# A change to a kernel

A Trainium2 kernel in raw Bass. Each change is traced through the code before it is run; then its result is given, and at the end why.

## The inputs

From the reference program:

~~~python
kernel_name = 'mk_flamingo_gated_d2_seqx_r4_046ee8'
~~~

The reference program's inputs, by name, type and shape:

~~~text
x: float32 [8, 256, 512]
ctx_2048: float32 [8, 256, 512]
g_xattn: float32 [2]
g_ffn: float32 [2]
L0_xattn_wq: float32 [512, 2048]
L0_xattn_wk: float32 [512, 512]
L0_xattn_wv: float32 [512, 512]
L0_xattn_wo: float32 [2048, 512]
L0_xattn_wk_ctx: float32 [512, 512]
L0_xattn_wv_ctx: float32 [512, 512]
L0_xattn_q_norm_w: float32 [128]
L0_xattn_k_norm_w: float32 [128]
L0_ffn_w_gate: float32 [512, 2048]
L0_ffn_w_up: float32 [512, 2048]
L0_ffn_w_down: float32 [2048, 512]
L1_ffn_w1: float32 [2048, 512]
L1_ffn_b1: float32 [2048]
L1_ffn_w2: float32 [512, 2048]
L1_ffn_b2: float32 [512]
~~~

## The kernel

This version passes the check below. Parts that the changes do not touch are left out, as marked.

~~~python
from contextlib import ExitStack
import numpy as np
import concourse.bass as bass
from concourse import mybir
F32 = mybir.dt.float32
F32R = mybir.dt.float32r
BF16 = mybir.dt.bfloat16
I32 = mybir.dt.int32
ALU = mybir.AluOpType
ACT = mybir.ActivationFunctionType
AX_X = mybir.AxisListType.X
P = 128
B, L, D = 8, 256, 512
PAIRS = B // 2
# ... lines 15 to 17 left out
HQ, HKV, HD = 16, 4, 128
GROUP = HQ // HKV
# ... lines 20 to 26 left out
class Counter:
    def __init__(self, sem, per):
        self.sem = sem
        self.per = per
    def start(self, eng):
        eng.sem_inc(self.sem, self.per)
    def at(self, turn, n):
        assert -self.per < n <= self.per
        return self.sem, turn * self.per + (self.per + n)
def wait_apart(eng, steps, turn, n, passed):
    eng.wait_ge(*steps.at(turn, n))
    eng.sem_inc(passed, 1)
# ... lines 39 to 44 left out
def three_passes(pe, out, terms, start=True, stop=True):
    for k, (wh, wl, xh, xl) in enumerate(terms):
# ... lines 47 to 50 left out
class Alloc:
# ... lines 52 to 60 left out
    def counter(self, name, per):
        return Counter(self.sem(name), per)
# ... lines 63 to 92 left out
class LayerNorm:
    def __init__(self, mem, x_arrived, x, spread=1):
# ... lines 95 to 103 left out
        self.passed = mem.sem("ln_passed")
    def statistics(self, dve, turn):
        dve.wait_ge(*self.x_arrived.at(turn, self.x_arrived.per))
        for t in range(TT):
            dve.bn_stats(self.bn[:, t, :], self.x[:, t, :]).then_inc(self.stats.sem, 1)
        for t in range(TT):
            wait_apart(dve, self.stats, turn, TT, self.passed)
# ... lines 111 to 126 left out
def turns(eng, body):
    with eng.Fori(0, PAIRS - 1) as turn:
        body(turn, True)
    body(PAIRS - 1, False)
def tile_steps(eng, step):
    def steps(turn, before, first, last):
        for t in range(first, last):
# ... lines 134 to 139 left out
    with eng.Fori(1, PAIRS) as turn:
        steps(turn, turn - 1, 0, TT)
    steps(PAIRS - 1, None, TT, 2 * TT)
# ... lines 143 to 146 left out
def keys_values(nc, io, c, scr):
    with ExitStack() as ctx:
# ... lines 149 to 154 left out
        weights = WeightSplit(mem, [(io[n].rearrange("(k p) n -> p k n", p=P), whole, w_hi[i][:], w_lo[i][:])
                                    for i, n in enumerate(names)])
# ... lines 157 to 161 left out
        ss = [mem.sb(f"ss{i}", [P, HKV]) for i in range(2)]
        sv = [mem.sb(f"sv{i}", [P, HKV]) for i in range(2)]
        rk = [mem.sb(f"rk{i}", [P, HKV]) for i in range(2)]
# ... lines 165 to 168 left out
        kt = [mem.sb(f"kt{s}", [P, HKV, TOK]) for s in range(SRC)]
        v_hi = [mem.sb(f"v_hi{s}", [P, TT, HKV * HD], F32R) for s in range(SRC)]
        v_lo = [mem.sb(f"v_lo{s}", [P, TT, HKV * HD], F32R) for s in range(SRC)]
# ... lines 172 to 201 left out
        passed = mem.sem("passed")
# ... lines 203 to 211 left out
        def _(sp):
# ... lines 213 to 230 left out
            def body(turn, more):
                if more:
                    sp.wait_ge(*T_full.at(turn, DC))
                    load_cx(turn + 1)
                    sp.wait_ge(*ln.xn_ready.at(turn, TT))
                    load_x(turn + 1)
                sp.wait_ge(*lo_done.at(turn, NB))
                sp.dma_start(scr.xt_hi[turn], t_hi[0][:].bitcast(F32)).then_inc(xt_stored.sem, 16)
                sp.dma_start(scr.xt_lo[turn], t_lo[0][:].bitcast(F32)).then_inc(xt_stored.sem, 16)
                for n in (TT, 2 * TT):
                    s, _ = source(n - 1)
                    wait_apart(sp, kt_done, turn, n, passed)
                    sp.dma_start(scr.k[turn, s], kt[s][:]).then_inc(kv_stored[s].sem, 16)
                    wait_apart(sp, v_done, turn, n, passed)
                    sp.dma_start(scr.v_hi[turn, s], v_hi[s][:].bitcast(F32)).then_inc(kv_stored[s].sem, 16)
                    sp.dma_start(scr.v_lo[turn, s], v_lo[s][:].bitcast(F32)).then_inc(kv_stored[s].sem, 16)
            turns(sp, body)
            for s in (xt_stored, *kv_stored):
                sp.wait_ge(s.sem, s.per * (PAIRS + 1))
        @block.gpsimd
        def _(pool):
# ... lines 252 to 256 left out
            def body(turn, more):
                for i in range(NT):
                    pool.wait_ge(*k_sums.at(turn, 2 * i + 2))
                    pool.wait_ge(*kn_ready.at(turn, i - 1))
                    pool.tensor_tensor(rk[i % 2][:], sv[i % 2][:], c.minus_half[:, 0:HKV],
                                       ALU.pow).then_inc(k_rstd.sem, 1)
                    if more and i == 2:
                        ln.gpsimd(pool, turn + 1, c.minus_half)
            ln.gpsimd(pool, 0, c.minus_half)
            turns(pool, body)
        @block.tensor
        def _(pe):
# ... lines 269 to 278 left out
            def turn_keys(turn, i):
                pe.wait_ge(*kn_ready.at(turn, i + 1))
                pe.wait_ge(*kt_done.at(turn, i - 1))
                for h in range(HKV):
# ... lines 283 to 291 left out
            def body(turn, more):
                for i in range(NT):
                    s, t = source(i)
                    if t == 0:
                        pe.wait_ge(*lo_done.at(turn, DC * (i // TT + 1)))
                    beside = [(turn, DC + 2 * t), (turn, DC + 2 * t + 1)] if s == 1 else \
                        [(turn + 1, 2 * t), (turn + 1, 2 * t + 1)] if more else []
                    if t >= 2:
                        beside = []
                    product(turn, i, wk[s], K[i % 2], k_mul, K_full)
                    for at in beside[:1]:
                        turn_bank(*at)
                    product(turn, i, wv[s], V[i % 2], v_done, V_full)
                    for at in beside[1:]:
                        turn_bank(*at)
                    if i >= 1:
                        turn_keys(turn, i - 1)
                turn_keys(turn, NT - 1)
            for n in range(DC):
                turn_bank(0, n)
            turns(pe, body)
        @block.scalar
        def _(act):
# ... lines 315 to 324 left out
            def keep_keys(turn, i):
                s, t = source(i)
                act.wait_ge(*KT_full.at(turn, i + 1))
                act.activation(kt[s][:, :, t * P:(t + 1) * P], KT[i % 2][:].rearrange("p (h q) -> p h q", h=HKV),
                               ACT.Copy).then_inc(kt_done.sem, 1)
            def body(turn, more):
                for i in range(NT):
                    s, t = source(i)
                    act.wait_ge(*K_full.at(turn, i + 1))
                    act.wait_ge(*k_sums.at(turn, 2 * (i - 2) + 1))
                    act.activation(sq[i % 2][:], K[i % 2][:], ACT.Square).then_inc(sq_done.sem, 1)
                    if t < 2:
                        for n in (2 * t, 2 * t + 1):
                            if s == 1:
                                split_hi(turn, DC + n)
                            elif more:
                                split_hi(turn + 1, n)
                    act.wait_ge(*V_full.at(turn, i + 1))
                    if t == 0:
                        act.wait_ge(*kv_stored[s].at(turn, 0))
                    act.activation(v_hi[s][:, t, :], V[i % 2][:], ACT.Copy).then_inc(v_hi_done.sem, 1)
                    if i >= 1:
                        keep_keys(turn, i - 1)
                keep_keys(turn, NT - 1)
# ... lines 349 to 354 left out
            turns(act, body)
        @block.vector
        def _(dve):
# ... lines 358 to 378 left out
            def body(turn, more):
                for i in range(NT):
                    s, t = source(i)
                    bank, r = K[i % 2][:], i % 2
                    dve.wait_ge(*sq_done.at(turn, i + 1))
                    dve.tensor_reduce(ss[r][:], sq[r][:].rearrange("p (h d) -> p h d", h=HKV), AX_X,
                                      ALU.add).then_inc(k_sums.sem, 1)
                    dve.wait_ge(*k_sums.at(turn, 2 * i + 1))
                    dve.wait_ge(*k_rstd.at(turn, i - 1))
                    dve.tensor_scalar(sv[r][:], ss[r][:], 1.0 / HD, EPS_RMS, ALU.mult, ALU.add).then_inc(k_sums.sem, 1)
                    if s == 0:
                        dve.tensor_tensor(by_head(by_cos[:]), by_head(bank), over_heads(cosw[:, t % 2, :], HKV), ALU.mult)
                        dve.tensor_tensor(by_head(by_sin[:]), halves(bank),
                                          over_heads(sinw[:, t % 2, :], HKV)[:, :, ::-1, :],
                                          ALU.mult).then_inc(k_mul.sem, 1)
                        dve.wait_ge(*k_mul.at(turn, i + 1))
                        dve.tensor_tensor(rotated[:], by_cos[:], by_sin[:], ALU.add).then_inc(k_add.sem, 1)
                        dve.wait_ge(*k_add.at(turn, t + 1))
                        src = rotated
                    else:
                        dve.tensor_tensor(by_cos[:].rearrange("p (h d) -> p h d", h=HKV),
                                          bank.rearrange("p (h d) -> p h d", h=HKV),
                                          kw[:].rearrange("p (a d) -> p a d", a=1).to_broadcast([P, HKV, HD]),
                                          ALU.mult).then_inc(k_mul.sem, 1)
                        dve.wait_ge(*k_mul.at(turn, i + 1))
                        src = by_cos
                    dve.wait_ge(*k_rstd.at(turn, i + 1))
                    dve.wait_ge(*KT_full.at(turn, i - 1))
                    dve.tensor_tensor(kn[r][:].rearrange("p (h d) -> p h d", h=HKV),
                                      src[:].rearrange("p (h d) -> p h d", h=HKV),
                                      rk[r][:].rearrange("p (h a) -> p h a", a=1).to_broadcast([P, HKV, HD]),
                                      ALU.mult).then_inc(kn_ready.sem, 1)
                    dve.wait_ge(*v_hi_done.at(turn, i + 1))
                    dve.tensor_tensor(v_lo[s][:, t, :], V[i % 2][:], v_hi[s][:, t, :].bitcast(F32),
                                      ALU.subtract).then_inc(v_done.sem, 1)
                    if t < 2:
                        for n in (2 * t, 2 * t + 1):
                            if s == 1:
                                split_lo(turn, DC + n)
                            elif more:
                                split_lo(turn + 1, n)
                    if more and i == 2:
                        ln.statistics(dve, turn + 1)
                    if more and i == 3:
                        ln.normalise(dve, turn + 1, T_full.at(turn + 1, 0))
            turns(dve, body)
def attention(nc, io, c, scr):
    with ExitStack() as ctx:
        mem = Alloc(ctx, nc, "at_")
        wq_hi = mem.sb("wq_hi", [P, DC, HQ * HD], F32R)
        wq_lo = mem.sb("wq_lo", [P, DC, HQ * HD], F32R)
# ... lines 430 to 433 left out
        k_ctx = mem.sb("k_ctx", [P, HKV, TOK])
        k_tok = mem.sb("k_tok", [P, HKV, TOK])
        v_hi = [mem.sb(f"v_hi{s}", [P, TT, HKV * HD], F32R) for s in range(2)]
        v_lo = [mem.sb(f"v_lo{s}", [P, TT, HKV * HD], F32R) for s in range(2)]
# ... lines 438 to 443 left out
        UNITS = HKV * 2 * 2
        S_N = UNITS * GROUP
# ... lines 446 to 448 left out
        rsum = mem.sb("rsum", [P, S_N])
        prob = [mem.sb(f"prob{i}", [P, GROUP, 2 * L]) for i in range(2)]
        weights = WeightSplit(mem, [(wq[:, :, g * GW:(g + 1) * GW], whole, wq_hi[:, :, g * GW:(g + 1) * GW],
                                     wq_lo[:, :, g * GW:(g + 1) * GW]) for g in range(HKV)], raw=prob)
        pt_hi = [mem.sb(f"pt_hi{i}", [P, GROUP * P], F32R) for i in range(4)]
        pt_lo = [mem.sb(f"pt_lo{i}", [P, GROUP * P], F32R) for i in range(4)]
        ot = [mem.sb(f"ot{i}", [P, GROUP, L]) for i in range(2)]
        cosw = mem.sb("cosw", [P, L])
        sinw = mem.sb("sinw", [P, L])
        qw = mem.sb("qw", [P, 1])
        mask_f = mem.sb("mask_f", [P, P])
        mask = mem.sb("mask", [P, P], BF16)
        S = [mem.bank(f"S{i}") for i in range(2)]
        PT = [mem.bank(f"PT{i}") for i in range(2)]
        O = mem.bank("O")
        Q = mem.bank("Q")
        R = mem.bank("R")
        units = [(g, b, qb) for g in range(HKV) for b in range(2) for qb in range(2)]
        blocks = [2 + qb + 1 for g, b, qb in units]
        first = [sum(blocks[:u]) for u in range(UNITS)]
        T_N = sum(blocks)
        def ahead(turn, more, u):
            g, i = divmod(u, GROUP)
            if u < UNITS - GROUP:
                return [(turn, GROUP * (g + 1) + i)]
            return [(turn + 1, i)] if more and u < UNITS else []
        xt_arrived = mem.counter("xt_arrived", 32)
        kv_arrived = [mem.counter(f"kv_arrived{g}", 96) for g in range(HKV)]
        Q_full = mem.counter("Q_full", HQ)
        q_sq = mem.counter("q_sq", HQ)
        R_full = mem.counter("R_full", HQ)
        r_read = mem.counter("r_read", HKV)
        r_ready = mem.counter("r_ready", HKV)
        q_mul = mem.counter("q_mul", HQ)
        q_ready = mem.counter("q_ready", HQ)
        S_full = mem.counter("S_full", S_N)
        max_done = mem.counter("max_done", S_N)
        bias_done = mem.counter("bias_done", S_N)
        exp_done = mem.counter("exp_done", S_N)
        rsum_done = mem.counter("rsum_done", S_N // 2)
        normed = mem.counter("normed", S_N)
        PT_full = mem.counter("PT_full", T_N)
        pt_hi_done = mem.counter("pt_hi_done", T_N)
        pt_done = mem.counter("pt_done", T_N)
        PV_done = mem.counter("PV_done", T_N)
        o_done = mem.counter("o_done", UNITS)
        o_stored = [mem.counter(f"o_stored{i}", HKV * 32) for i in range(2)]
        setup = mem.sem("setup")
        passed = mem.sem("passed")
        tables = mem.sem("tables")
        ctx.callback(mem.end)
# ... lines 500 to 506 stand in the diff
            sp.dma_start(qw[:], io["L0_xattn_q_norm_w"].rearrange("(p a) -> p a", a=1)).then_inc(setup, 16)
            sp.dma_start(mask_f[:], io["c_diag_mask"]).then_inc(setup, 16)
            def load_xt(turn):
                sp.dma_start(xt_hi[:].bitcast(F32), scr.xt_hi[turn]).then_inc(xt_arrived.sem, 16)
                sp.dma_start(xt_lo[:].bitcast(F32), scr.xt_lo[turn]).then_inc(xt_arrived.sem, 16)
            weights.load(sp, 0)
            load_xt(0)
            weights.load(sp, 1)
            def load_kv(turn, g):
                own = slice(g * HD, (g + 1) * HD)
                for s, k in ((1, k_ctx), (0, k_tok)):
                    sp.dma_start(k[:, g, :], scr.k[turn, s, :, g, :]).then_inc(kv_arrived[g].sem, 16)
                    for v, dram in ((v_hi[s], scr.v_hi), (v_lo[s], scr.v_lo)):
                        sp.dma_start(v[:, :, own].bitcast(F32), dram[turn, s, :, :, own]).then_inc(kv_arrived[g].sem, 16)
            for n in range(2, HKV):
# ... lines 522 to 533 stand in the diff
                s.start(pool)
            def add(turn, i):
                g, h = divmod(i, GROUP)
                pool.wait_ge(*q_mul.at(turn, i + 1))
                if h == 0:
                    pool.wait_ge(*S_full.at(turn, 16 * (g - 1)))
                pool.tensor_tensor(qt[g % 2][:, h, :], by_cos[i % 2][:], by_sin[i % 2][:],
                                   ALU.add).then_inc(q_ready.sem, 1)
            def factors(turn, g):
                pool.wait_ge(*r_read.at(turn, g + 1))
                pool.wait_ge(*exp_done.at(turn, 16 * (g - 1)))
                pool.tensor_tensor(rq[g % 2][:], qv[:], c.minus_half[:, 0:GROUP * TT],
                                   ALU.pow).then_inc(r_ready.sem, 1)
            def norm(turn, u, h):
                s = GROUP * u + h
                n = blocks[u] * P
                wait_apart(pool, rsum_done, turn, s // 2 + 1, passed)
                pool.tensor_scalar(prob[u % 2][:, h, 0:n], prob[u % 2][:, h, 0:n], rsum[:, s:s + 1], 1.0,
                                   ALU.mult, ALU.mult).then_inc(normed.sem, 1)
            def body(turn, more):
                for u in range(UNITS):
                    for h in range(GROUP):
                        norm(turn, u, h)
                    for t, i in ahead(turn, more, u):
                        if i % GROUP == GROUP - 1:
                            factors(t, i // GROUP)
                        add(t, i)
            for i in range(GROUP):
                add(0, i)
            factors(0, 0)
            turns(pool, body)
        @block.tensor
        def _(pe):
            for s in (Q_full, R_full, S_full, PT_full, PV_done):
                s.start(pe)
            pe.wait_ge(tables, 3)
            def project(turn, i):
                g = i // GROUP
                if i == 0:
                    pe.wait_ge(*xt_arrived.at(turn, 32))
                pe.wait_ge(weights.ready, g + 1)
                pe.wait_ge(*q_mul.at(turn, i))
                pe.wait_ge(*q_sq.at(turn, i))
                own = slice(i * HD, (i + 1) * HD)
                three_passes(pe, Q[:], [(wq_hi[:, k, own], wq_lo[:, k, own], xt_hi[:, k, :], xt_lo[:, k, :])
                                        for k in range(DC)]).then_inc(Q_full.sem, 1)
            def square_sums(turn, i):
                g, h = divmod(i, GROUP)
                pe.wait_ge(*q_sq.at(turn, i + 1))
                if h == 0:
                    pe.wait_ge(*r_read.at(turn, g))
# ... lines 585 to 588 left out
            def scores(turn, u, h):
                g, b, qb = units[u]
                s = GROUP * u + h
                if h == 0 and u % GROUP == 0:
                    pe.wait_ge(*kv_arrived[g].at(turn, 96))
                if u % GROUP == 0:
                    pe.wait_ge(*q_ready.at(turn, GROUP * g + h + 1))
                pe.wait_ge(*exp_done.at(turn, s - 1))
                bank = S[s % 2]
                q = qt[g % 2][:, h, b * L + qb * P:b * L + (qb + 1) * P]
                pe.matmul(bank[:, 0:L], q, k_ctx[:, g, b * L:(b + 1) * L], start=True, stop=True)
                pe.matmul(bank[:, L:L + (qb + 1) * P], q, k_tok[:, g, b * L:b * L + (qb + 1) * P],
                          start=True, stop=False)
                pe.matmul(bank[:, L + qb * P:L + (qb + 1) * P], c.ident_bf[:], mask[:],
                          start=False, stop=True).then_inc(S_full.sem, 1)
            def turn_probs(turn, u, kb):
                e = first[u] + kb
                pe.wait_ge(*pt_done.at(turn, e - 1))
                for h in range(GROUP):
                    if kb == 0:
                        pe.wait_ge(*normed.at(turn, GROUP * u + h + 1))
                    last = pe.transpose(PT[e % 2][:, h * P:(h + 1) * P], prob[u % 2][:, h, kb * P:(kb + 1) * P],
                                        c.ident[:])
                last.then_inc(PT_full.sem, 1)
            def values(turn, u, kb):
                g, b, qb = units[u]
                e = first[u] + kb
                pe.wait_ge(*pt_done.at(turn, e + 1))
                if kb == 0:
                    pe.wait_ge(*o_done.at(turn, u))
                s, at = 1 if kb < 2 else 0, (slice(None), 2 * b + kb % 2, slice(g * HD, (g + 1) * HD))
                three_passes(pe, O[:], [(v_hi[s][at], v_lo[s][at], pt_hi[e % 4][:], pt_lo[e % 4][:])],
                             start=(kb == 0), stop=(kb == blocks[u] - 1)).then_inc(PV_done.sem, 1)
            def body(turn, more):
                for u in range(UNITS + 1):
                    if u < UNITS:
                        scores(turn, u, 0)
                        scores(turn, u, 1)
                    if u >= 2 and blocks[u - 2] == 4:
                        values(turn, u - 2, 2)
                    if u >= 1:
                        turn_probs(turn, u - 1, 0)
                    if u >= 2:
                        values(turn, u - 2, blocks[u - 2] - 1)
                    if u >= 1:
                        turn_probs(turn, u - 1, 1)
                    for at in ahead(turn, more, u):
                        project(*at)
                    for i in range(2):
                        if u < UNITS:
                            scores(turn, u, 2 + i)
                        if u >= 1:
                            values(turn, u - 1, i)
                    if u >= 1:
                        turn_probs(turn, u - 1, 2)
                    for at in ahead(turn, more, u):
                        square_sums(*at)
                    if u >= 1 and blocks[u - 1] == 4:
                        turn_probs(turn, u - 1, 3)
                for kb in range(2, blocks[UNITS - 1]):
                    values(turn, UNITS - 1, kb)
            for i in range(GROUP):
                project(0, i)
                if i >= 1:
                    square_sums(0, i - 1)
            square_sums(0, GROUP - 1)
# ... lines 655 to 661 stand in the diff
                act.wait_ge(*R_full.at(turn, i - 1))
                act.activation(sq[i % 2][:], Q[:], ACT.Square).then_inc(q_sq.sem, 1)
            def exps(turn, u, h):
                g, b, qb = units[u]
                s = GROUP * u + h
                n = blocks[u] * P
                col = h * TT + 2 * b + qb
                act.wait_ge(*bias_done.at(turn, s + 1))
                if h == 0:
                    act.wait_ge(*PT_full.at(turn, first[u - 1] if u else first[UNITS - 1] - T_N))
                act.activation(prob[u % 2][:, h, 0:n], S[s % 2][:, 0:n], ACT.Exp, bias=bias[:, s:s + 1],
                               scale=rq[g % 2][:, col:col + 1], accum_out=sums[:, s:s + 1]).then_inc(exp_done.sem, 1)
            def keep_probs(turn, u, kb):
                e = first[u] + kb
                act.wait_ge(*PT_full.at(turn, e + 1))
                act.wait_ge(*PV_done.at(turn, e - 3))
                act.activation(pt_hi[e % 4][:], PT[e % 2][:], ACT.Copy).then_inc(pt_hi_done.sem, 1)
            def keep_output(turn, u):
                g, b, qb = units[u]
                act.wait_ge(*PV_done.at(turn, first[u] + blocks[u]))
                if qb == 0:
# ... lines 683 to 693 stand in the diff
                        exps(turn, u, 0)
                        exps(turn, u, 1)
                    if u >= 2:
                        keep_output(turn, u - 2)
                    if u >= 1:
                        keep_probs(turn, u - 1, 0)
                        keep_probs(turn, u - 1, 1)
                    for at in ahead(turn, more, u):
                        square(*at)
                    if u < UNITS:
                        exps(turn, u, 2)
                        exps(turn, u, 3)
                    if u >= 1:
                        for kb in range(2, blocks[u - 1]):
                            keep_probs(turn, u - 1, kb)
                keep_output(turn, UNITS - 1)
            for i in range(GROUP):
                weights.split_hi(act, i)
# ... lines 712 to 719 stand in the diff
                s.start(dve)
            dve.wait_ge(setup, 4 * 16)
            dve.tensor_scalar(cosw[:], cosw[:], qw[:, 0:1], None, ALU.mult).then_inc(tables, 1)
            dve.tensor_scalar(sinw[:], sinw[:], qw[:, 0:1], None, ALU.mult).then_inc(tables, 1)
            dve.tensor_copy(mask[:], mask_f[:]).then_inc(tables, 1)
            dve.wait_ge(tables, 3)
            def rotate(turn, i):
                r = i % 2
                dve.wait_ge(*Q_full.at(turn, i + 1))
                dve.wait_ge(*q_sq.at(turn, i + 1))
                dve.wait_ge(*q_ready.at(turn, i - 1))
                for out, bank, tab in ((by_cos[r][:], Q[:], cosw[:]),
                                       (by_sin[r][0:64, :], Q[64:128, :], sinw[64:128, :]),
                                       (by_sin[r][64:128, :], Q[0:64, :], sinw[0:64, :])):
                    n = out.shape[0]
                    last = dve.tensor_tensor(out.rearrange("p (b l) -> p b l", b=2),
                                             bank.rearrange("p (b l) -> p b l", b=2),
                                             tab.rearrange("p (a l) -> p a l", a=1).to_broadcast([n, 2, L]), ALU.mult)
                last.then_inc(q_mul.sem, 1)
            def factors(turn, g):
                dve.wait_ge(*R_full.at(turn, GROUP * (g + 1)))
                dve.wait_ge(*r_ready.at(turn, g))
                dve.tensor_scalar(qv[:], R[:, 0:GROUP * TT], EPS_RMS * HD, None, ALU.add).then_inc(r_read.sem, 1)
            def maximum(turn, u, h):
                g, b, qb = units[u]
                s = GROUP * u + h
                col = h * TT + 2 * b + qb
                dve.wait_ge(*S_full.at(turn, s + 1))
                dve.tensor_reduce(nmax[:, s:s + 1], S[s % 2][:, 0:blocks[u] * P], AX_X, ALU.max,
                                  negate=True).then_inc(max_done.sem, 1)
                dve.wait_ge(*max_done.at(turn, s + 1))
                if s % 16 == 0:
                    dve.wait_ge(*r_ready.at(turn, g + 1))
                dve.tensor_tensor(bias[:, s:s + 1], nmax[:, s:s + 1], rq[g % 2][:, col:col + 1],
                                  ALU.mult).then_inc(bias_done.sem, 1)
            def over_sums(turn, s):
                dve.wait_ge(*exp_done.at(turn, s + 2))
                dve.reciprocal(rsum[:, s:s + 2], sums[:, s:s + 2]).then_inc(rsum_done.sem, 1)
            def split_probs(turn, u, kb):
                i = first[u] + kb
                dve.wait_ge(*pt_hi_done.at(turn, i + 1))
                dve.tensor_tensor(pt_lo[i % 4][:], PT[i % 2][:], pt_hi[i % 4][:].bitcast(F32),
                                  ALU.subtract).then_inc(pt_done.sem, 1)
            def body(turn, more):
                for u in range(UNITS + 1):
                    if u < UNITS:
                        maximum(turn, u, 0)
                        maximum(turn, u, 1)
                    if u >= 1:
                        split_probs(turn, u - 1, 0)
                        split_probs(turn, u - 1, 1)
                    if u < UNITS:
                        over_sums(turn, GROUP * u)
                        maximum(turn, u, 2)
                        maximum(turn, u, 3)
                    if u >= 1:
                        split_probs(turn, u - 1, 2)
                    if u < UNITS:
                        over_sums(turn, GROUP * u + 2)
                    if u >= 1 and blocks[u - 1] == 4:
                        split_probs(turn, u - 1, 3)
                    for t, i in ahead(turn, more, u):
                        if i % GROUP == GROUP - 1:
                            factors(t, i // GROUP)
                        rotate(t, i)
# ... lines 785 to 788 left out
            turns(dve, body)
def down(nc, io, c, scr, tag, w, gate, x_from, x_to):
    with ExitStack() as ctx:
# ... lines 792 to 813 left out
        def _(sp):
            for s in (*a_arrived, *x_arrived, *y_stored):
                s.start(sp)
            def load_a(turn, t):
                sp.dma_start(a[t][:], scr.wide[turn, t]).then_inc(a_arrived[t].sem, 16)
# ... lines 819 to 832 left out
            with sp.Fori(0, PAIRS - 1) as turn:
# ... lines 834 to 841 left out
            for t in range(TT):
                store_y(PAIRS - 1, t)
            for s in y_stored:
                sp.wait_ge(s.sem, 16 * (PAIRS + 1))
        @block.tensor
        def _(pe):
            Y_full.start(pe)
            with pe.Fori(0, PAIRS) as turn:
# ... lines 850 to 861 left out
        def _(act):
# ... lines 863 to 874 left out
            with act.Fori(1, PAIRS) as turn:
# ... lines 876 to 878 left out
        def _(dve):
# ... lines 880 to 901 left out
            with dve.Fori(1, PAIRS) as turn:
# ... lines 903 to 909 left out
            add(PAIRS - 1, TT - 1)
def gate_up(nc, io, c, scr):
    with ExitStack() as ctx:
# ... lines 913 to 950 left out
        def _(sp):
            for s in (x_arrived, *h_stored):
                s.start(sp)
            sp.dma_start(x[:], scr.x[0][0]).then_inc(x_arrived.sem, 16)
            weights.load_all(sp)
            def body(turn, more):
                if more:
                    sp.wait_ge(*ln.xn_ready.at(turn, TT))
                    sp.dma_start(x[:], scr.x[0][turn + 1]).then_inc(x_arrived.sem, 16)
                for q in range(NC):
                    sp.wait_ge(*sparse.at(turn, SP * (q + 1)))
                    for t in range(TT):
                        sp.dma_start(scr.wide[turn, t, :, 4 * q:4 * q + 4, :],
                                     h[q % 2][:, :, t * P:(t + 1) * P]).then_inc(h_stored[q % 2].sem, 16)
            turns(sp, body)
            for s in h_stored:
                sp.wait_ge(s.sem, 2 * 64 * (PAIRS + 1))
        @block.gpsimd
        def _(pool):
            ln.rstd_ready.start(pool)
            with pool.Fori(0, PAIRS) as turn:
                ln.gpsimd(pool, turn, c.minus_half)
        @block.tensor
        def _(pe):
# ... lines 975 to 982 left out
            def body(turn, more):
                for i in range(IC):
                    q, j = divmod(i, 4)
                    if more and i == IC - 1:
                        turn_xn(turn + 1)
                    for n, bank, freed, full in (("g", G[i % 2], silu_done, G_full), ("u", U[i % 2], h_done, U_full)):
                        pe.wait_ge(weights.ready, 2 * q + (1 if n == "g" else 2))
                        pe.wait_ge(*freed.at(turn, i - 1))
                        for k in range(DC):
                            if i == 0 and n == "g":
                                pe.wait_ge(*lo_done.at(turn, k + 1))
                            last = three_passes(pe, bank[:], [(w_hi[n][q][:, k, j, :], w_lo[n][q][:, k, j, :],
                                                               n_hi[:, k, :], n_lo[:, k, :])],
                                                start=(k == 0), stop=(k == DC - 1))
                        last.then_inc(full.sem, 1)
            turn_xn(0)
            turns(pe, body)
        @block.scalar
        def _(act):
# ... lines 1002 to 1012 left out
            def body(turn, more):
                for i in range(IC):
                    act.wait_ge(*G_full.at(turn, i + 1))
                    act.wait_ge(*h_done.at(turn, i - 1))
                    act.activation(silu[i % 2][:], G[i % 2][:], ACT.Silu).then_inc(silu_done.sem, 1)
                    if i % 4 == 0 and i >= 4:
                        sizes(turn, i // 4 - 1)
                if more:
                    split_n(turn + 1)
                sizes(turn, NC - 1)
# ... lines 1023 to 1028 left out
            turns(act, body)
        @block.vector
        def _(dve):
# ... lines 1032 to 1074 left out
            def body(turn, more):
                for i in range(IC):
                    q, j = divmod(i, 4)
                    product(turn, i)
                    if more and i == 4:
                        ln.statistics(dve, turn + 1)
                    if more and i == 8:
                        ln.normalise(dve, turn + 1, T_full.at(turn + 1, 0))
                    if q >= 1 and j >= 1:
                        choose(turn, q - 1, j - 1)
                if more:
                    split_n(turn + 1)
                for step in range(3):
                    choose(turn, NC - 1, step)
# ... lines 1089 to 1094 left out
            turns(dve, body)
def cross(nc, io, c, scr):
    with ExitStack() as ctx:
# ... lines 1098 to 1106 left out
        NU = TT * HP
# ... lines 1108 to 1110 left out
        ot = [mem.sb(f"ot{i}", [P, D]) for i in range(2)]
        o = [mem.sb(f"o{i}", [P, D]) for i in range(2)]
        y = mem.sb("y", [P, TT, D])
        after = mem.sb("after", [P, P], I32)
# ... lines 1115 to 1132 left out
        exp_done = mem.counter("exp_done", NU)
        PT_full = mem.counter("PT_full", NU)
        pt_done = mem.counter("pt_done", NU)
        PV_done = mem.counter("PV_done", NU)
# ... lines 1137 to 1139 left out
        o_done = mem.counter("o_done", TT)
# ... lines 1141 to 1144 left out
        passed = mem.sem("passed")
# ... lines 1146 to 1155 left out
        def _(sp):
# ... lines 1157 to 1159 left out
            with sp.Fori(0, PAIRS) as turn:
                sp.wait_ge(*PV_done.at(turn, 0))
                sp.dma_start(cx[:], io["ctx_2048"][turn]).then_inc(cx_arrived.sem, 16)
                sp.wait_ge(*y_done.at(turn, 0))
                sp.dma_start(x[:], scr.x[1][turn]).then_inc(x_arrived.sem, 16)
        @block.gpsimd
        def _(pool):
            ln.rstd_ready.start(pool)
            with pool.Fori(0, PAIRS) as turn:
                ln.gpsimd(pool, turn, c.minus_half)
        @block.tensor
        def _(pe):
            for s in (T_full, S_full, PT_full, PV_done, O_turned):
                s.start(pe)
            pe.wait_ge(masks, 4)
            with pe.Fori(0, PAIRS) as turn:
# ... lines 1176 to 1189 left out
                def scores(u):
                    b, hp, qb = place(u)
                    t = 2 * b + qb
                    pe.wait_ge(*exp_done.at(turn, u - 3))
                    n = (qb + 1) * P
# ... lines 1195 to 1198 left out
                def turn_probs(u):
                    pe.wait_ge(*exp_done.at(turn, u + 1))
# ... lines 1201 to 1210 left out
                def values(u):
                    b, hp, qb = place(u)
                    pe.wait_ge(*pt_done.at(turn, u + 1))
                    if hp == 0:
                        pe.wait_ge(*o_done.at(turn, 2 * b + qb - 1))
                    for a in range(2):
                        head = 2 * hp + a
                        rows = slice(head % 4 * HD1, (head % 4 + 1) * HD1)
                        for kb in range(2):
                            last = pe.matmul(O[qb][rows, head // 4 * P:(head // 4 + 1) * P],
                                             cx[:, 2 * b + kb, head * HD1:(head + 1) * HD1], pt[u % 2][:, 2 * a + kb, :],
                                             start=(kb == 0), stop=(kb == 1))
                    last.then_inc(PV_done.sem, 1)
                def turn_outputs(t):
                    pe.wait_ge(*ot_done.at(turn, t + 1))
                    for k in range(DC):
                        last = pe.transpose(O[t % 2][:, k * P:(k + 1) * P], ot[t % 2][:, k * P:(k + 1) * P], c.ident[:])
# ... lines 1228 to 1244 left out
        def _(act):
            for s in (hi_done, t_kept, exp_done, pt_done, ot_done, y_stored):
                s.start(act)
            with act.Fori(0, PAIRS) as turn:
# ... lines 1249 to 1271 left out
                def keep_probs(u):
                    act.wait_ge(*PT_full.at(turn, u + 1))
                    act.wait_ge(*PV_done.at(turn, u - 1))
                    act.activation(pt[u % 2][:].rearrange("p a q -> p (a q)"), PT[u % 2][:],
                                   ACT.Copy).then_inc(pt_done.sem, 1)
                def keep_outputs(t):
                    act.wait_ge(*PV_done.at(turn, 2 * HP * (t // 2 + 1) - 1 + t % 2))
                    act.wait_ge(*O_turned.at(turn, t - 1))
                    act.activation(ot[t % 2][:], O[t % 2][:], ACT.Copy).then_inc(ot_done.sem, 1)
                for u in range(NU + 3):
                    if u >= 3:
                        keep_probs(u - 3)
                    if u < NU:
                        b, hp, qb = place(u)
                        act.wait_ge(*max_done.at(turn, u + 1))
                        act.wait_ge(*PT_full.at(turn, u - 3))
                        for a in range(2):
                            head = 2 * hp + a
                            last = act.activation(prob[u % 4][:, a, :], S[u % 4][:, a * L:(a + 1) * L], ACT.Exp,
                                                  bias=nmax[:, u, a:a + 1], accum_out=sums[:, 2 * b + qb, head:head + 1])
                        last.then_inc(exp_done.sem, 1)
# ... lines 1293 to 1298 left out
                act.dma_start(scr.x[2][turn], y[:]).then_inc(y_stored.sem, 16)
            act.wait_ge(y_stored.sem, 16 * (PAIRS + 1))
        @block.vector
        def _(dve):
            for s in (lo_done, t_kept_dve, masked_done, max_done, rsum_done, o_done, y_done, ln.stats, ln.xn_ready):
# ... lines 1304 to 1310 left out
            with dve.Fori(0, PAIRS) as turn:
# ... lines 1312 to 1334 left out
                def maximum(u):
                    b, hp, qb = place(u)
                    bank = S[u % 4][:].rearrange("p (a l) -> p a l", a=2)
                    wait_apart(dve, S_full, turn, u + 1, passed)
                    dve.copy_predicated(bank[:, :, qb * P:(qb + 1) * P],
# ... lines 1340 to 1343 left out
                def finish(t):
                    dve.wait_ge(*exp_done.at(turn, 2 * HP * (t // 2 + 1) - 1 + t % 2))
# ... lines 1346 to 1348 left out
                    dve.tensor_tensor(o[t % 2][:].rearrange("p (h d) -> p h d", h=H1),
                                      O[t % 2][:].rearrange("p (h d) -> p h d", h=H1),
                                      rsum[:, t, :].rearrange("p (h a) -> p h a", a=1).to_broadcast([P, H1, HD1]),
                                      ALU.mult).then_inc(o_done.sem, 1)
                    if t == 0:
                        dve.wait_ge(*y_stored.at(turn, 0))
                    dve.wait_ge(*o_done.at(turn, t + 1))
# ... lines 1356 to 1364 left out
def quantised_ffn(nc, io, c, scr, out):
    with ExitStack() as ctx:
# ... lines 1367 to 1380 left out
        junk = [mem.sb(f"junk{i}", [P, n]) for i, n in enumerate((D, INNER))]
# ... lines 1382 to 1438 left out
        def _(sp):
# ... lines 1440 to 1450 left out
            with sp.Fori(0, PAIRS) as turn:
                for t in range(TT):
                    sp.wait_ge(*xb_done.at(turn, t + 1 - TT))
                    sp.dma_start(x[:, t, :], scr.x[2][turn, :, t, :]).then_inc(x_arrived[t].sem, 16)
# ... lines 1455 to 1524 left out
        def _(act):
# ... lines 1526 to 1597 left out
            for s in y_stored:
                act.wait_ge(s.sem, 16 * (PAIRS + 1))
# ... lines 1600 to 1695 left out
class Scratch:
    def __init__(self, nc, kind="Internal"):
        def dram(name, shape, dt=F32):
            return nc.dram_tensor(name, shape, dt, kind=kind).ap()
        self.xt_hi = dram("xt_hi", [PAIRS, P, DC, TOK])
        self.xt_lo = dram("xt_lo", [PAIRS, P, DC, TOK])
        self.k = dram("keys", [PAIRS, 2, P, HKV, TOK])
        self.v_hi = dram("values_hi", [PAIRS, 2, P, TT, HKV * HD])
        self.v_lo = dram("values_lo", [PAIRS, 2, P, TT, HKV * HD])
        self.wide = dram("wide", [PAIRS, TT, P, IC, P])
        self.x = [dram(f"x_after{i}", [PAIRS, P, TT, D]) for i in range(3)]
# ... lines 1707 to 1715 left out
    after = np.arange(L)[None, :] > np.arange(L)[:, None]
# ... lines 1717 to 1725 left out
def build(nc, io, out, stages=(1, 2, 3, 4, 5, 6, 7), kind="Internal"):
# ... lines 1727 to 1730 left out
    with ExitStack() as ctx:
        c = Consts(ctx, nc)
        scr = Scratch(nc, kind)
        if 1 in stages:
            keys_values(nc, io, c, scr)
        if 2 in stages:
            attention(nc, io, c, scr)
        if 3 in stages:
            down(nc, io, c, scr, "o_", io["L0_xattn_wo"].rearrange("(i c p) n -> i p c n", p=P, c=4), 0, io["x"], scr.x[0])
        if 4 in stages:
            gate_up(nc, io, c, scr)
        if 5 in stages:
            down(nc, io, c, scr, "d_", io["L0_ffn_w_down"].rearrange("(i q j) n -> i q j n", j=4, q=P), 2,
                 scr.x[0], scr.x[1])
        if 6 in stages:
            cross(nc, io, c, scr)
        if 7 in stages:
            quantised_ffn(nc, io, c, scr, out)
# ... lines 1749 to 1765 left out
~~~

## The check

Each version is built for the chip and then run in the instruction-level simulator with its race detector on. The run must end, and the outputs must be finite and agree with the reference within bounds. A version can fail by a data race, a semaphore race, a deadlock, NaN or inf, wrong values, a read of memory that it has not written, or a refusal by the build. The simulator fills memory that was never written with NaN and refuses most reads of bytes that still belong to an earlier tile.

## Change 1, to the kernel above

~~~diff
--- before.py
+++ after.py
@@ -500,7 +500,7 @@
         block = ctx.enter_context(nc.Block())
         @block.sync
         def _(sp):
-            for s in (xt_arrived, *kv_arrived):
+            for s in (xt_arrived, *kv_arrived, *o_stored):
                 s.start(sp)
             sp.dma_start(cosw[:], io["c_cos_head"]).then_inc(setup, 16)
             sp.dma_start(sinw[:], io["c_sin_head"]).then_inc(setup, 16)
@@ -522,12 +522,21 @@
                 weights.load(sp, n)
             for g in range(HKV):
                 load_kv(0, g)
-            with sp.Fori(0, PAIRS - 1) as turn:
-                sp.wait_ge(*Q_full.at(turn, HQ))
-                load_xt(turn + 1)
-                for g in range(HKV):
-                    sp.wait_ge(*PV_done.at(turn, first[4 * g + 3] + blocks[4 * g + 3]))
-                    load_kv(turn + 1, g)
+            def body(turn, more):
+                for u, (g, b, qb) in enumerate(units):
+                    if more and u == UNITS - GROUP:
+                        sp.wait_ge(*Q_full.at(turn, HQ))
+                        load_xt(turn + 1)
+                    if qb == 1:
+                        wait_apart(sp, o_done, turn, u + 1, passed)
+                        for t in range(2):
+                            sp.dma_start(scr.wide[turn, 2 * b + t, :, GROUP * g:GROUP * (g + 1), :],
+                                         ot[b][:, :, t * P:(t + 1) * P]).then_inc(o_stored[b].sem, 16)
+                    if more and b == 1 and qb == 1:
+                        load_kv(turn + 1, g)
+            turns(sp, body)
+            for s in o_stored:
+                sp.wait_ge(s.sem, s.per * (PAIRS + 1))
         @block.gpsimd
         def _(pool):
             for s in (r_ready, q_ready, normed):
@@ -655,7 +664,7 @@
             turns(pe, body)
         @block.scalar
         def _(act):
-            for s in (q_sq, exp_done, pt_hi_done, o_done, *o_stored):
+            for s in (q_sq, exp_done, pt_hi_done, o_done):
                 s.start(act)
             def square(turn, i):
                 act.wait_ge(*Q_full.at(turn, i + 1))
@@ -683,11 +692,6 @@
                     act.wait_ge(*o_stored[b].at(turn, 32 * g))
                 act.activation(ot[b][:, :, qb * P:(qb + 1) * P], O[:].rearrange("p (h q) -> p h q", h=GROUP),
                                ACT.Copy).then_inc(o_done.sem, 1)
-                if qb == 1:
-                    act.wait_ge(*o_done.at(turn, u + 1))
-                    for t in range(2):
-                        act.dma_start(scr.wide[turn, 2 * b + t, :, GROUP * g:GROUP * (g + 1), :],
-                                      ot[b][:, :, t * P:(t + 1) * P]).then_inc(o_stored[b].sem, 16)
             def body(turn, more):
                 for u in range(UNITS + 1):
                     if u < UNITS:
@@ -712,8 +716,6 @@
                 square(0, i)
             act.wait_ge(weights.ready, HKV)
             turns(act, body)
-            for s in o_stored:
-                act.wait_ge(s.sem, s.per * (PAIRS + 1))
         @block.vector
         def _(dve):
             for s in (r_read, q_mul, max_done, bias_done, rsum_done, pt_done):
~~~

### Trace

1. The diff, in order.
 - Hunk 1: `o_stored` (two counters, per = HKV*32 = 128) joins the list that sync starts.
 - Hunk 2: sync's `Fori` loop becomes `body(turn, more)` over the 16 units, run by `turns`. It holds the `load_xt` wait on `Q_full`, a new `wait_apart` on `o_done` with `passed`, the stores of `ot[b]` to `scr.wide`, and `load_kv` without its `PV_done` wait. The final `o_stored` waits follow.
 - Hunk 3: scalar no longer starts `o_stored`.
 - Hunk 4: scalar loses the `o_done` wait and the two stores in `keep_output`.
 - Hunk 5: scalar loses the final `o_stored` waits.

2. Hunk 1 and hunk 3: is `o_stored` started exactly once? Sync starts both by 128, and scalar's list no longer names them. Scalar's printed wait is `act.wait_ge(*o_stored[b].at(turn, 32 * g))`, which at turn 0, g = 0 is 0*128 + 128 + 0 = 128, met by the start alone. At g = 1 it is 160, which needs both 16-increments of group 0's stores for that b. One group stores 2*16 = 32 per b, four groups 128, so per = 128 agrees. The final wait is 128*(4 + 1) = 640 = 128 start + 4 turns * 128. The counts close.

3. Hunk 2, the stores. Is `ot[b]` complete when sync reads it? The units are enumerated with qb innermost, so units 4g and 4g+1 fill b = 0, and 4g+2 and 4g+3 fill b = 1. The store is issued at qb == 1 after `o_done` reaches u + 1, which counts both ACTIVATEs of that buffer; the increment is attached to the ACTIVATE. Slices `[:, :, t*P:(t+1)*P]` cover the L = 256 columns with t = 0, 1, and the DRAM slice is the one scalar used. Reuse of `ot[b]` by the next group is held by scalar's `o_stored` wait. Writer and reader are ordered both ways.

4. `wait_apart` on sync also adds 1 to `passed`, which GpSimd increments in `norm`. Can some wait be met by either engine's increment? No printed line in `attention` waits on `passed`; it is only incremented. What `mem.end` does with it is left out. No printed line makes this a fault.

5. `load_kv(turn + 1, g)` lost its wait on `PV_done` at `first[4g+3] + blocks[4g+3]`. Are group g's reads of K and V finished? It now runs at b = 1, qb = 1, so at u = 4g + 3, after `o_done` reaches 4g + 4. Scalar's `keep_output(4g+3)` first does `act.wait_ge(*PV_done.at(turn, first[u] + blocks[u]))`, the very value removed. The Trainium skill (the TensorE page) says matmuls start and complete in program order, so the earlier score matmuls of the group are done too. The overwrite is covered through `o_done`.

6. `load_xt(turn + 1)` still follows `Q_full.at(turn, HQ)`, so the last projection of the turn has read `xt_hi` and `xt_lo`. No overwrite hazard. What precedes it on sync has changed, though: formerly it stood first in the turn. Now units 0 to 11 come before it, because the condition is `u == UNITS - GROUP` = 16 - 4 = 12.

7. Question: does anything sync waits for at u <= 11 depend on that load? Sync's waits at turn 0 are `o_done` at u = 1, 3, 5, 7, 9, 11. The last asks for at(0, 12) = 0*16 + 16 + 12 = 28, that is, `keep_output` of unit 11. Until it passes, `load_xt(1)` is not issued. At that point `xt_arrived` holds 32 (start) + 32 (`load_xt(0)`) = 64.

8. The tensor side at loop u = 12, turn 0, more True. The order is: `scores(0, 12, 0)` and `scores(0, 12, 1)`; `values(0, 10, 2)` only if `blocks[10]` is 4 (unit 10 has qb = 0, so it is 3 and this is skipped); `turn_probs(0, 11, 0)`; `values(0, 10, 2)` as the last block; `turn_probs(0, 11, 1)`; then `for at in ahead(turn, more, u): project(*at)`. In `ahead`, u = 12 fails `u < UNITS - GROUP`, g = 3 and i = 0, so it returns `[(turn + 1, 0)]`, which is (1, 0). `project(1, 0)` has i == 0 and executes `pe.wait_ge(*xt_arrived.at(turn, 32))` with turn = 1: 1*32 + 32 + 32 = 96. The semaphore is at 64, and only `load_xt(1)` brings it to 96.

9. Can unit 11's output be finished before that wait? `blocks[11]` = 2 + 1 + 1 = 4. Its value products are `values(u - 1, i)` for i = 0, 1 at loop u = 12, after the `project` line; then `values(u - 2, 2)` and `values(u - 2, 3)` at loop u = 13. All four stand behind `project(1, 0)` in tensor's own stream. `keep_output(0, 11)` on scalar waits for `PV_done` at first[11] + 4. With blocks alternating 3 and 4, first[11] = 5*7 + 3 = 38, so the count is 42, while tensor has finished only units 0 to 10, 38 blocks. Scalar therefore cannot raise `o_done` to 28.

10. The circle closes: sync at u = 11 waits for `o_done` 28; scalar needs `PV_done` for unit 11; tensor is held in `project(1, 0)` for `xt_arrived` 96; and that needs `load_xt(1)`, which sync issues at u = 12. Could the previous stops let sync get past earlier? At u = 9 sync needs unit 9's output: `values(9, ...)` finish at tensor loop 11, before any next-turn projection, so sync does reach u = 11 and stops there. No timing avoids it; the order is fixed in each engine's stream.

11. Was this closed in the earlier code? There sync's first act in the turn was the `Q_full` wait, at(0, 16), met by `project(0, 15)` at tensor loop 11, so `load_xt(1)` was free of unit 11's output. That independence is what the change removes.

12. Hunks 4 and 5: with the stores gone, scalar's self-wait on `o_done` has no remaining printed consumer on scalar, and the final drain is on sync. Nothing further is lost in the printed lines.

13. Weighing: stores, counts, K/V reloads and the shared `passed` hold on the printed lines. The cycle in step 10 is met in the first turn on every schedule, before later turns can produce any values. The forecast is a deadlock among sync, tensor and scalar.

Verdict before the run: it deadlocks (chance of passing: 3 in 100).

### Result

The version deadlocked.

~~~text
DeadlockException: Deadlock detected!
simulate(): machine quiescent with 7 timeline(s) still parked — deadlock:
  Core 0: PE waits for SP, SP waits for ACT, ACT waits for PE.
  The program has branches, so an instruction said to be still to come may never run.
  Core 0: PE is stuck at I-3730 (EventSemaphore, just before kernel.py:47): at_xt_arrived (Sem104) is 64 and must be >= 96. SP I-1818 (DMACopy, kernel.py:510) would add 16, but comes 17 instructions after I-1778, where SP is stuck; 1 more instruction would add to it.
  Core 0: SP is stuck at I-1778 (EventSemaphore, just before kernel.py:533): at_o_done (Sem126) is 27 and must be >= 28. ACT I-5357 (Activation, kernel.py:693) adds 1 on each pass of its loop, and ACT is stuck in that loop at I-5800; 31 more instructions would add to it.
  Core 0: ACT is stuck at I-5800 (RegisterAlu, just before kernel.py:672): at_Q_full (Sem109) is 32 and must be >= 33. PE I-2662 (Matmult, kernel.py:49) adds 1 on each pass of its loop, and PE is stuck in that loop at I-3730; 27 more instructions would add to it.
  Core 0: DVE is stuck at I-7058 (TensorReduce, kernel.py:750): at_S_full (Sem116) is 114 and must be >= 115. PE I-2636 (Matmult, kernel.py:611) adds 1 on each pass of its loop, and PE is stuck in that loop at I-3730; 127 more instructions would add to it.
  Core 0: PL is stuck at I-2209 (EventSemaphore, just before kernel.py:560): at_rsum_done (Sem120) is 57 and must be >= 58. DVE I-6436 (Reciprocal, kernel.py:759) adds 1 on each pass of its loop, and DVE is stuck in that loop at I-7058; 63 more instructions would add to it.
~~~

## Trying a fix

Step 10 found the circle: PE lacks `at_xt_arrived` 96, SP lacks `at_o_done` 28. ACT parks earlier than step 9 has it, in `square(1, 0)` at `at_Q_full` 33. The repair must issue `load_xt` after unit 9's store but before unit 11's wait.

~~~diff
--- before.py
+++ after.py
@@ -525,5 +525,5 @@
             def body(turn, more):
                 for u, (g, b, qb) in enumerate(units):
-                    if more and u == UNITS - GROUP:
+                    if more and u == UNITS - GROUP - 1:
                         sp.wait_ge(*Q_full.at(turn, HQ))
                         load_xt(turn + 1)
~~~

At u = 11 the load precedes `wait_apart`. Its `Q_full` wait needs `project(turn, 15)` at tensor loop 11, and the `o_stored` counts that scalar needs by then come from stores sync has already issued. The overwrite of `xt_hi` and `xt_lo` stays behind all sixteen projections. The K/V reload stays ordered through `o_done`. What remains is a fault the deadlock hid, chiefly `passed` being incremented by two engines; nothing printed waits on it. Chance of passing: 90 in 100.

The patched version passed the check.

The pass confirms that issuing `load_xt` at u = 11, ahead of unit 11's `wait_apart`, breaks the cycle; the patched version was not run on a chip. It cures the fault and adds no wait. Change 1 stays whole: sync still makes the stores. The load still stands behind the output waits up to unit 9, so that much of its former independence is given up. The lower bound given in the try, that the load must come after unit 9's store, is too strict. Up to `project(turn, 15)` at tensor loop 11, tensor needs `keep_output` only as far as unit 8, whose `o_stored` wait needs unit 5's store, so on the printed lines the load could already follow that store.

## Why change 1 failed

An in-order queue must not place a load behind a wait that can be met only after the load has been consumed. The rule comes from the program order in the code, and the run confirms it. Before the change, sync's turn began with the `Q_full` wait and `load_xt`, with no `o_done` wait ahead of them. The circle is in the program itself, so a chip would hang too (not run).

The trace in hindsight. Steps 7 to 10 decided the case, and they hold but for the place where scalar parks.

Step 9 names the `PV_done` wait for unit 11 as what holds scalar. Scalar parks earlier, in `square(1, 0)`, which waits for a projection that also stands behind the missing load. The circle is the same.

Step 4 rests partly on the left-out `mem.end`. The patched version keeps both engines' increments of `passed` and the `load_kv` order of step 5, so the checker accepts those; for the chip that settles nothing.

To carry over. When loads and stores are merged onto one in-order issuing queue, check for each load whether an output wait now ahead of it depends on an engine that must first consume that load; compare the consumer's loop index at which that output wait can be met (13 here) with the index at which the consumer waits for the load (12 here).
